# A change to a kernel

A Trainium2 kernel in raw Bass. Each change is traced through the code before it is run; then its result is given, and at the end why.

## The inputs

From the reference program:

~~~python
kernel_name = 'mk_decoder_postln_d1_seqx_r2_e54a83'
~~~

The reference program's inputs, by name, type and shape:

~~~text
x: float32 [2, 2048, 512]
ctx_512: float32 [2, 77, 256]
L0_attn_norm_w: float32 [512]
L0_attn_in_proj_w: float32 [6160, 512]
L0_attn_conv_w: float32 [5120, 4]
L0_attn_conv_b: float32 [5120]
L0_attn_dt_bias: float32 [16]
L0_attn_A_log: float32 [16]
L0_attn_D_skip: float32 [16]
L0_attn_gnorm_w: float32 [1024]
L0_attn_out_proj_w: float32 [512, 1024]
L0_xattn_Wq: float32 [512, 1024]
L0_xattn_Wk: float32 [256, 1024]
L0_xattn_Wv: float32 [256, 1024]
L0_xattn_Wo: float32 [1024, 512]
L0_xattn_bo: float32 [512]
L0_ffn_ln1_g: float32 [512]
L0_ffn_ln1_b: float32 [512]
L0_ffn_w1: float32 [2048, 512]
L0_ffn_b1: float32 [2048]
L0_ffn_ln2_g: float32 [2048]
L0_ffn_ln2_b: float32 [2048]
L0_ffn_w2: float32 [512, 2048]
L0_ffn_b2: float32 [512]
~~~

## The kernel

This version passes the check below. Parts that the changes do not touch are left out, as marked.

~~~python
from contextlib import ExitStack
import numpy as np
import concourse.bass as bass
from concourse import mybir
F32 = mybir.dt.float32
F16 = mybir.dt.float16
BF16 = mybir.dt.bfloat16
ALU = mybir.AluOpType
ACT = mybir.ActivationFunctionType
AX = mybir.AxisListType
P = 128
NC = 4
T = NC * P
DM = 512
KD = DM // P
DI = 1024
KI = DI // P
H = 16
HD = 64
G = 128
PAIRS = H // 2
TILES = 5
FILLS = TILES + 1
# ... lines 24 to 27 left out
WSCALE = 256.0
EPS = 1e-5
FAR = -3e38
SERIES = [1 / 13, 1 / 11, 1 / 9, 1 / 7, 1 / 5, 1 / 3]
def mixer(nc, x_d, norm_d, winT_d, conv_d, convb_d, dtb_d, alog_d, dskip_d, gnorm_d, woutT_d, cum_d, ecum_d, w_d, x1_d, B, NB):
    NBLK = B * NB
    N = NBLK * PAIRS
    ctx = ExitStack()
    with ctx:
# ... lines 37 to 40 left out
        bank = {n: ctx.enter_context(nc.psum_tensor("m_" + n, [P, 512], F32))
                for n in ("pj0", "pj1", "tp0", "tp1", "sc0", "sc1", "psY", "psI")}
        pj = [bank["pj0"], bank["pj1"]]
# ... lines 44 to 51 stand in the diff
        wolo = sb("wolo", [P, KI, DM], F16)
        xs = [sb(f"xs{i}", [P, 2, KD, T], F16) for i in range(2)]
        xin = sb("xin", [P, NC, DM])
        ybuf = sb("ybuf", [P, KI, T])
        yhl = sb("yhl", [P, 2, KI, T], F16)
# ... lines 57 to 71 left out
        cumB = sb("cumB", [P, 2, T])
        dec = sb("dec", [P, 2, T])
# ... lines 74 to 77 left out
        tabs = {n: sb(n, [P, H * NC]) for n in
                ("u", "nu", "nab", "rel", "v", "rc", "s1", "sq", "po", "a", "ws")}
        tabs["d2"] = tabs["nu"]
        both = {n: sb(n, [P, 2, H * NC]) for n in ("dt", "ncum", "w", "dl")}
        cumT = sb("cumT", [H * NC, P])
        ecumT = sb("ecumT", [H * NC, P])
        ident, tri, sfx, ones = (sb(n, [P, P]) for n in ("ident", "tri", "sfx", "ones"))
# ... lines 85 to 87 left out
        nw = sb("nw", [P, KD])
# ... lines 89 to 93 left out
        dsk = sb("dsk", [P, H])
        skip = sb("skip", [P, PAIRS])
        half = sb("half", [P, NC])
        ss, vr, rs, vr2, rs2, vr3, rs3 = (sb(n, [P, NC]) for n in ("ss", "vr", "rs", "vr2", "rs2", "vr3", "rs3"))
        st6 = sb("st6", [P, NC, 6])
# ... lines 99 to 107 stand in the diff
            if count > 0:
                eng.wait_ge(S[name], count)
        def per_head(t, it):
            at = it % PAIRS * 2 * NC
            return t[:, it // PAIRS % 2, at:at + 2 * NC].rearrange("p (h c) -> p c h", c=NC).unsqueeze(3).broadcast_to([P, NC, 2, HD])
        def chp(t):
            return t[:, :].rearrange("p (c h d) -> p c h d", c=NC, h=2)
        def column(name, it, h, c):
            at = it % PAIRS * 2 * NC + h * NC + c
            return both[name][:, it // PAIRS % 2, at:at + 1]
# ... lines 118 to 126 left out
        def split_matmul(eng, out, ahi, alo, bhi, blo, n):
            for k in range(n):
                eng.matmul(out, ahi(k), bhi(k), start=(k == 0), stop=False)
                eng.matmul(out, ahi(k), blo(k), start=False, stop=False)
                mm = eng.matmul(out, alo(k), bhi(k), start=False, stop=(k == n - 1))
            return mm
        block = ctx.enter_context(nc.Block())
        @block.sync
        def _(sp):
# ... lines 136 to 139 left out
            def stage_in(n):
                after(sp, "lo_cut", (n - 1) * FILLS)
                for t in range(FILLS):
                    col = col_of(n, t)
                    sp.dma_start(stage[n % 2][:, t, :].rearrange("p (k n) -> p k n", k=KD), win[:, :, col:col + P]).then_inc(S[f"staged{n % 2}"], 16)
            def stage_out(s):
                sp.wait_ge(S["lo_cut"], (PAIRS - 1 + s) * FILLS)
# ... lines 147 to 163 stand in the diff
            def spread_decay(it):
                after(sp, "yst", it * 2)
                for h in range(2):
                    at = (it % PAIRS * 2 + h) * NC
                    row = ecum_d[it // PAIRS % 2, at:at + NC, :].rearrange("r l -> (r l)")
                    sp.dma_start(ecB[h * HD:(h + 1) * HD, :], row.partition_broadcast(HD)).then_inc(S["ecum_in"], 16)
            def pass_cum(blk):
# ... lines 171 to 179 stand in the diff
            load_x(0)
            sp.dma_start(nw[:, :], norm_d).then_inc(S["const_in"], 16)
            sp.dma_start(stage_dt[:, :, :], win[:, :, DTCOL:NPROJ]).then_inc(S["dt_staged"], 16)
            for dst, src in ((cw[:, :, :], conv_d), (cb[:, :], convb_d), (gw[:, :], gnorm_d),
# ... lines 184 to 225 left out
        def _(pool):
# ... lines 227 to 250 left out
            def state(it):
                after(pool, "yi_full", it)
                after(pool, "h", it * 8)
                if it // PAIRS % NB == 0:
                    pool.memset(hc[:, 0, :], 0.0).then_inc(S["hc0"], 1)
                else:
                    pool.tensor_copy(hc[:, 0, :], hst[:, it % PAIRS, :]).then_inc(S["hc0"], 1)
            def select(it):
                pool.wait_ge(S["cum_in"], it * 16 + 16)
                square = cumB[:, :, :].rearrange("p h (c l) -> p (h c) l", c=NC)
                pool.affine_select(out=square, in_=square, compare_op=ALU.is_ge, fill=FAR, base=0,
                                   pattern=[[0, 2 * NC], [1, P]], channel_multiplier=-1).then_inc(S["masked"], 1)
# ... lines 263 to 275 left out
            def norm_power(blk, c):
                pool.wait_ge(S["ln_v"], blk * NC + c + 1)
                pool.tensor_tensor(rs3[:, c:c + 1], vr3[:, c:c + 1], half[:, 0:1], ALU.pow).then_inc(S["ln_r"], 1)
# ... lines 279 to 283 left out
            for it in range(N):
                blk, j = it // PAIRS, it % PAIRS
                n, more, ends = it + 1, it + 1 < N, j == 0 and blk > 0
                state(it)
                if more:
                    head(n, 0)
                if ends:
                    add_square(it - 1)
# ... lines 292 to 307 stand in the diff
                        head(n, 2)
                    if it:
                        add_square(it - 1)
                if more:
                    tail(n, 2)
                    head(n, 3)
                    tail(n, 3)
# ... lines 315 to 330 stand in the diff
                norm_power(NBLK - 1, c)
        @block.tensor
        def _(pe):
            def project(n, t):
                slot = n % 2
# ... lines 336 to 343 left out
                else:
                    pe.wait_ge(S["evac"], n * TILES + t - 1)
                if n < PAIRS:
# ... lines 347 to 380 stand in the diff
                for c in range(NC):
                    mm = pe.matmul(psI[:, c:c + 1], sqsum[:, c * P:(c + 1) * P], ones[:, 0:1], start=True, stop=True)
                mm.then_inc(S["ss_full"], 1)
# ... lines 384 to 406 stand in the diff
            sums(0)
            for t in range(3, FILLS):
                project(0, t)
            for it in range(N):
                blk, j = it // PAIRS, it % PAIRS
                X = xbc[it % 2]
                more, ends = it + 1 < N, j == 0 and blk > 0
                next_too = blk + 1 < NBLK
                def feat(t, c):
                    return X[:, t * T + c * P:t * T + (c + 1) * P]
                def turn(t, dst, full):
                    for c in range(NC):
                        tr = pe.transpose(dst[:, c * P:(c + 1) * P], feat(t, c), ident[:, :])
# ... lines 420 to 427 stand in the diff
                turn(1, tp[1], "b0T")
                if more:
                    project(it + 1, 0)
# ... lines 431 to 448 stand in the diff
                    mm.then_inc(S["sc_full"], 1)
                pe.wait_ge(S["b_evac"], it * 2 + 2)
                for c in range(NC):
                    for h in range(2):
                        mm = pe.matmul(tp[1][:, c * P + h * HD:c * P + (h + 1) * HD], bn[:, h, c * P:(c + 1) * P],
                                       xw[:, c * P + h * HD:c * P + (h + 1) * HD], start=True, stop=True)
                mm.then_inc(S["s_full"], 1)
                if ends:
                    spread_rstd(blk - 1)
# ... lines 458 to 499 stand in the diff
            spread_rstd(NBLK - 1)
            for c in range(NC):
                output(NBLK - 1, c)
        @block.scalar
        def _(act):
            def cut_high(n, t):
                slot = n % 2
# ... lines 507 to 513 stand in the diff
                act.activation(wohi[:, s * KD + k, :], stage[s][:, k, :], ACT.Copy, scale=gws[:, s * KD + k:s * KD + k + 1]).then_inc(S["hi_cut"], 1)
            def evac(n, t):
                g = n * TILES + t
                act.wait_ge(S["pj_full"], n * FILLS + t + 1)
                slot_free(act, n, t)
                after(act, "tail", g - 1 if t % 2 == 0 and t else (g if t == 0 else g - (2 if t == 1 else 1)))
                ch = tile_of(n, t)
                act.activation(raw[t % 2][:, CONV - 1:CONV - 1 + T], pj[t % 2][:, :], ACT.Copy, scale=1 / WSCALE)
                act.activation(xbc[n % 2][:, t * T:(t + 1) * T], pj[t % 2][:, :], ACT.Identity,
                               scale=cw3[:, ch:ch + 1], bias=cb[:, ch:ch + 1]).then_inc(S["evac"], 1)
            def silu(n, t):
                act.wait_ge(S[f"conv{t % 2}"], conv_step(n, t, CONV - 1))
                act.activation(xbc[n % 2][:, t * T:(t + 1) * T], xbc[n % 2][:, t * T:(t + 1) * T], ACT.Silu).then_inc(S["silu"], 1)
# ... lines 527 to 537 left out
                act.activation(sq[j % 2][:, :] if j else sqsum[:, :], ybuf[:, j, :], ACT.Square).then_inc(S["gsq"], 1)
            def turned_back(it, h):
# ... lines 540 to 552 stand in the diff
                for c in range(NC):
                    after(act, "sumsq", blk * NC + c)
                    act.activation(junk[:, :], xin[:, c, :], ACT.Square, accum_out=ss[:, c:c + 1]).then_inc(S["sumsq"], 1)
# ... lines 556 to 562 stand in the diff
                    act.wait_ge(S["lo_cut"], PAIRS * FILLS + 2 * KD)
                after(act, "o_full", blk * NC - NC + c + 1)
                act.activation(yhi[:, :, c * P:(c + 1) * P], ybuf[:, :, c * P:(c + 1) * P], ACT.Copy).then_inc(S["y_hi"], 1)
            def twice(blk):
                act.wait_ge(S["xr_in"], blk * 16 + 16)
                for c in range(NC):
                    act.activation(xr[:, c, :], xr[:, c, :], ACT.Copy, scale=2.0).then_inc(S["xr_two"], 1)
            def exp_u(blk):
# ... lines 571 to 582 stand in the diff
            act.wait_ge(S["const_in"], 7 * 16)
            for k in range(KD):
                x_high(0, k)
            for t in range(FILLS):
# ... lines 587 to 602 left out
            for it in range(N):
                blk, j = it // PAIRS, it % PAIRS
                n, more, ends = it + 1, it + 1 < N, j == 0 and blk > 0
                next_too = blk + 1 < NBLK
                cut = it + 2 if it + 2 < PAIRS else None
                gate_silu(it)
                silu(it, 4)
# ... lines 610 to 670 stand in the diff
                y_high(NBLK - 1, c)
        @block.vector
        def _(dve):
            def cut_low(n, t):
                slot = n % 2
                dve.wait_ge(S["hi_cut"], n * FILLS + t + 1)
                dve.scalar_tensor_tensor(out=wp[slot][:, t, 1].rearrange("p k n -> p (k n)"), in0=stage[slot][:, t, :], scalar=WSCALE,
                                         in1=wp[slot][:, t, 0].rearrange("p k n -> p (k n)"), op0=ALU.mult, op1=ALU.subtract).then_inc(S["lo_cut"], 1)
# ... lines 679 to 693 left out
            def convolved(n, t):
                for k in range(CONV - 1):
                    conv(n, t, k)
# ... lines 697 to 699 left out
            def scale_input(blk, c):
                dve.wait_ge(S["rstd"], blk + 1)
                dve.tensor_scalar(xin[:, c, :], xin[:, c, :], rs[:, c:c + 1], None, ALU.mult).then_inc(S["x_scaled"], 1)
# ... lines 703 to 716 stand in the diff
                dve.tensor_scalar(tabs["nu"][:, :], tabs["u"][:, :], -1.0, None, ALU.mult).then_inc(S["dt_chain"], 1)
                dve.tensor_scalar(tabs["rel"][:, :], tabs["u"][:, :], 0.0, None, ALU.max).then_inc(S["dt_chain"], 1)
            def dt_minus_abs(blk):
                behind(blk, 2)
                dve.tensor_tensor(tabs["nab"][:, :], tabs["u"][:, :], tabs["nu"][:, :], ALU.min).then_inc(S["dt_chain"], 1)
# ... lines 722 to 736 left out
            def dt_series(blk, i):
                behind(blk, 9 + i)
                dve.scalar_tensor_tensor(out=tabs["po"][:, :], in0=tabs["po"][:, :], scalar=SERIES[i], in1=tabs["sq"][:, :],
                                         op0=ALU.add, op1=ALU.mult).then_inc(S["dt_chain"], 1)
            def dt_log_half(blk):
                behind(blk, 9 + len(SERIES))
                dve.scalar_tensor_tensor(out=tabs["po"][:, :], in0=tabs["po"][:, :], scalar=1.0, in1=tabs["s1"][:, :],
                                         op0=ALU.add, op1=ALU.mult).then_inc(S["dt_chain"], 1)
            def dt_whole(blk):
                behind(blk, 10 + len(SERIES))
                dve.scalar_tensor_tensor(out=both["dt"][:, blk % 2, :], in0=tabs["po"][:, :], scalar=2.0, in1=tabs["rel"][:, :],
# ... lines 748 to 761 stand in the diff
                after(dve, "y_full", it)
                after(dve, "w_set", it // PAIRS + 1)
                for dst, by in ((xdt, "dt"), (xw, "w")):
                    dve.tensor_tensor(chp(dst), chp(tp[0]), per_head(both[by], it), ALU.mult).then_inc(S["scaled"], 1)
            def gate(it):
                dve.wait_ge(S["ysum"], it + 1)
# ... lines 768 to 774 stand in the diff
                if c == 0:
# ... lines 776 to 778 left out
                for h in range(2):
                    if c:
                        dve.wait_ge(S["h"], it * 8 + 2 * c + h - 1)
                    dst = hc[:, c + 1, h * HD:(h + 1) * HD] if c < NC - 1 else hst[:, it % PAIRS, h * HD:(h + 1) * HD]
                    dve.scalar_tensor_tensor(out=dst, in0=hc[:, c, h * HD:(h + 1) * HD], scalar=column("dl", it, h, c),
                                             in1=tp[1][:, c * P + h * HD:c * P + (h + 1) * HD], op0=ALU.mult, op1=ALU.add).then_inc(S["h"], 1)
            def inner(it):
                dve.wait_ge(S["y_full"], it + 1)
                after(dve, "ysum", it)
                dve.scalar_tensor_tensor(out=xD[:, :], in0=xbc[it % 2][:, 0:T], scalar=skip[:, it % PAIRS:it % PAIRS + 1], in1=psY[:, :],
                                         op0=ALU.mult, op1=ALU.add).then_inc(S["yst"], 1)
            def carried(it):
                dve.wait_ge(S["yi_full"], it + 1)
                dve.wait_ge(S["ecum_in"], it * 32 + 32)
                dve.tensor_tensor(yi[:, :], psI[:, :], ecB[:, :], ALU.mult).then_inc(S["yst"], 1)
            def gate_var(blk):
                dve.wait_ge(S["ss_full"], blk + 1)
                dve.tensor_scalar(vr2[:, :], psI[:, 0:NC], 1 / DI, EPS, ALU.mult, ALU.add).then_inc(S["gvar"], 1)
# ... lines 797 to 803 stand in the diff
                dve.tensor_tensor(ylo[:, :, part], ybuf[:, :, part], yhi[:, :, part], ALU.subtract).then_inc(S["y_lo"], 1)
            def add_input(blk, c):
# ... lines 806 to 816 left out
            def normalise(blk, c):
                dve.wait_ge(S["ln_r"], blk * NC + c + 1)
                dve.tensor_scalar(xr[:, c, :], xr[:, c, :], mv[:, c, 0:1], rs3[:, c:c + 1], ALU.subtract, ALU.mult).then_inc(S["ln_out"], 1)
# ... lines 820 to 851 left out
            dve.wait_ge(S["skip_set"], 2)
# ... lines 853 to 858 stand in the diff
                cut_low(1, t)
            for it in range(N):
                blk, j = it // PAIRS, it % PAIRS
                n, more, ends = it + 1, it + 1 < N, j == 0 and blk > 0
                last, next_too = j == PAIRS - 1, blk + 1 < NBLK
                cut = it + 2 if it + 2 < PAIRS else None
# ... lines 865 to 917 stand in the diff
                    continue
                if last and next_too:
# ... lines 920 to 969 stand in the diff
            scale_y(b, 0)
            scale_y(b, 1)
            y_low(b, 0)
# ... lines 973 to 982 left out
CHAIN = 9 + len(SERIES) + 3
M_CTX = 77
# ... lines 985 to 987 left out
KF = DF // P
PW = 2 * M_CTX
PER_BANK = 3
# ... lines 991 to 995 left out
def attention_ffn(nc, x1_d, ctxT_d, wq_d, wk_d, wv_d, wo_d, bo_d, g1_d, n1_d, w1T_d, b1_d, g2_d, n2_d, w2T_d, b2_d, out_d, B, NB):
# ... lines 997 to 999 left out
    with ctx:
        def sb(name, shape, dt=F32):
            return ctx.enter_context(nc.sbuf_tensor("a_" + name, shape, dt))
        bank = [ctx.enter_context(nc.psum_tensor(f"a_bank{i}", [P, 512], F32)) for i in range(8)]
# ... lines 1004 to 1010 left out
        KB = sb("KB", [P, B, PAIRS, PW])
        V = sb("V", [P, B, DI])
# ... lines 1013 to 1041 left out
        ident = sb("ident", [P, P])
        ident16 = sb("ident16", [P, P], BF16)
        ones = sb("ones", [P, P])
# ... lines 1045 to 1056 left out
        S = {n: ctx.enter_context(nc.semaphore("a_" + n)) for n in (
            "held rows_in ctx_in kv_in const_set q_in o_in w1_in0 w1_in1 w2_in0 w2_in1 hi_cut lo_cut absum abs_all wstep rounded wdone kfull vfull kput vput kzero "
            "xa_in0 xa_in1 x1b_set x2b_set pw_c pw_d pw_e pw_f g2_mul n2_add "
            "xT xhi xlo q_full q_put sc_full p_sub p_exp p_done pstep ptT ptput pv_full ohi olo wo_full "
            "cst x2_set dst_ hq_set hq_T hqT_put f1_full h1_set gelu est squared h_norm qst h2_set h2_T h2T_put f2_full fst_ out_set stored0 stored1").split()}
        def split_matmul(eng, out, a_hi, a_lo, b_hi, b_lo, n):
            for k in range(n):
                eng.matmul(out, a_hi(k), b_hi(k), start=(k == 0), stop=False)
                eng.matmul(out, a_hi(k), b_lo(k), start=False, stop=False)
                mm = eng.matmul(out, a_lo(k), b_hi(k), start=False, stop=(k == n - 1))
            return mm
# ... lines 1068 to 1532 left out
    ecum_d = nc.dram_tensor("ecums", [2, H * NC, P], F32, kind="Internal").ap()
    w_d = nc.dram_tensor("parts", [PAIRS, P, FILLS * 2 * KD * P], F16, kind="Internal").ap()
# ... lines 1535 to 1538 left out
def kernel(**inputs):
# ... lines 1540 to 1545 left out
    B, L, _ = inputs["x"].shape
# ... lines 1547 to 1568 left out
~~~

## The check

Each version is built for the chip and then run in the instruction-level simulator with its race detector on. The run must end, and the outputs must be finite and agree with the reference within bounds. A version can fail by a data race, a semaphore race, a deadlock, NaN or inf, wrong values, a read of memory that it has not written, or a refusal by the build. The simulator fills memory that was never written with NaN and refuses most reads of bytes that still belong to an earlier tile.

## Change 1, to the kernel above

~~~diff
--- before.py
+++ after.py
@@ -44,8 +44,9 @@
         tp = [bank["tp0"], bank["tp1"]]
         sc = [bank["sc0"], bank["sc1"]]
         psY, psI = bank["psY"], bank["psI"]
-        turned = tp + sc
-        made = [psY, sc[0], sc[1], sc[0]]
+        def turned(blk, k):
+            return sc[k % 2] if blk or k < 2 else tp[k % 2]
+        made = [sc[0], sc[1], psY, sc[0]]
         wp = [sb(f"wp{i}", [P, FILLS, 2, KD, P], F16) for i in range(2)]
         wdt = sb("wdt", [P, 2, KD, H], F16)
         wohi = sb("wohi", [P, KI, DM], F16)
@@ -99,9 +100,9 @@
         mv = sb("mv", [P, NC, 2])
         S = {n: sem("m_" + n) for n in (
             "held const_in const_set cw_set skip_set a_set neg_a dt_staged dt_cut_hi dt_cut_lo "
-            "staged0 staged1 hi_cut lo_cut w_out w_in0 w_in1 "
+            "staged0 staged1 hi_cut lo_cut w_out0 w_out1 w_in0 w_in1 "
             "x_in sumsq var rstd x_scaled xT_tr x_hi x_lo dt_full dt_chain v_exp tab_full tab_read tab_exp w_set "
-            "cum_out cum_in ecum_in h_zero "
+            "cum_out ecum_out cum_in ecum_in h_zero "
             "pj_full evac head tail conv0 conv1 silu z_silu xT b0T b1T b_evac sc_full s_full y_full yi_full exp masked scaled g h hc0 yst ysum "
             "gated gsq squared ss_full gvar grstd rs_full y_scaled y_hi y_lo xr_in xr_two o_full ln_a ln_st ln_ag ln_v ln_r ln_out stored").split()}
         def after(eng, name, count):
@@ -147,17 +148,18 @@
                 sp.dma_start(stage[s][:, 0:KD, :], wout[:, s]).then_inc(S[f"staged{s}"], 16)
             def keep_weights(n):
                 sp.wait_ge(S["lo_cut"], (n + 1) * FILLS)
-                sp.dma_start(w_d[n], wp[n % 2][:, :, :, :, :].rearrange("p i s k n -> p (i s k n)")).then_inc(S["w_out"], 16)
+                sp.dma_start(w_d[n], wp[n % 2][:, :, :, :, :].rearrange("p i s k n -> p (i s k n)")).then_inc(S[f"w_out{n % 2}"], 16)
             def load_weights(m):
                 sp.wait_ge(S["pj_full"], (m - 1) * FILLS)
                 if m < PAIRS + 2:
-                    sp.wait_ge(S["w_out"], 16 * PAIRS)
+                    for slot in range(2):
+                        sp.wait_ge(S[f"w_out{slot}"], 16 * PAIRS // 2)
                 sp.dma_start(wp[m % 2][:, :, :, :, :].rearrange("p i s k n -> p (i s k n)"), w_d[m % PAIRS]).then_inc(S[f"w_in{m % 2}"], 16)
             def load_x(blk):
                 after(sp, "xT_tr", blk * KD)
                 sp.dma_start(xin[:, :, :], rows(x_d, blk)).then_inc(S["x_in"], 16)
             def spread_cum(it):
-                after(sp, "exp", it)
+                after(sp, "exp", it * 2)
                 j = it % PAIRS
                 row = cum_d[it // PAIRS % 2, j * 2 * NC:(j + 1) * 2 * NC, :].rearrange("r l -> (r l)")
                 sp.dma_start(cumB[:, :, :].rearrange("p h t -> p (h t)"), row.partition_broadcast(P)).then_inc(S["cum_in"], 16)
@@ -171,9 +173,10 @@
                 sp.wait_ge(S["tab_read"], blk * 2 + 2)
                 sp.dma_start(cum_d[blk % 2], cumT[:, :]).then_inc(S["cum_out"], 16)
                 sp.wait_ge(S["tab_exp"], blk * 3 + 3)
-                sp.dma_start(ecum_d[blk % 2], ecumT[:, :]).then_inc(S["cum_out"], 16)
-                sp.wait_ge(S["cum_out"], blk * 32 + 32)
+                sp.dma_start(ecum_d[blk % 2], ecumT[:, :]).then_inc(S["ecum_out"], 16)
+                sp.wait_ge(S["cum_out"], blk * 16 + 16)
                 spread_cum(blk * PAIRS)
+                sp.wait_ge(S["ecum_out"], blk * 16 + 16)
             def store(blk, c):
                 sp.wait_ge(S["ln_out"], blk * NC + c + 1)
                 sp.dma_start(rows(x1_d, blk)[:, c, :], xr[:, c, :]).then_inc(S["stored"], 16)
@@ -292,16 +295,16 @@
                     if more:
                         tail(n, 0)
                         head(n, 1)
+                    select(it)
                     gate_power(blk - 1)
                     if more:
                         tail(n, 1)
                         head(n, 2)
-                    select(it)
                 else:
                     if more:
                         tail(n, 0)
                         head(n, 1)
-                        if j == PAIRS - 2 and blk + 1 < NBLK:
+                        if j == 3 and blk + 1 < NBLK:
                             input_power(blk + 1)
                         tail(n, 1)
                     if more:
@@ -315,16 +318,12 @@
                     head(n, 4)
                 if j < PAIRS - 1:
                     select(n)
-                if ends:
-                    norm_power(blk - 1, 0)
                 if more:
                     tail(n, 4)
-                if ends:
-                    norm_power(blk - 1, 1)
-                    norm_power(blk - 1, 2)
                 add_y(it)
                 if ends:
-                    norm_power(blk - 1, 3)
+                    for c in range(NC):
+                        norm_power(blk - 1, c)
             add_square(N - 1)
             gate_power(NBLK - 1)
             for c in range(NC):
@@ -347,34 +346,29 @@
                     pe.wait_ge(S["lo_cut"], n * FILLS + t + 1)
                 split_matmul(pe, pj[t % 2][:, :], lambda k: wp[slot][:, t, 0, k, :], lambda k: wp[slot][:, t, 1, k, :],
                              lambda k: x[:, 0, k, :], lambda k: x[:, 1, k, :], KD).then_inc(S["pj_full"], 1)
-            def turn_input(blk):
+            def turn_input(blk, k):
                 pe.wait_ge(S["x_scaled"], blk * NC + NC)
-                after(pe, "h", blk * PAIRS * 8 - 8)
-                after(pe, "g", blk * PAIRS * 2 - 2)
-                after(pe, "b_evac", blk * PAIRS * 2 - 2)
-                for k in range(KD):
-                    for c in range(NC):
-                        tr = pe.transpose(turned[k][:, c * P:(c + 1) * P], xin[:, c, k * P:(k + 1) * P], ident[:, :])
-                    tr.then_inc(S["xT_tr"], 1)
+                for c in range(NC):
+                    tr = pe.transpose(turned(blk, k)[:, c * P:(c + 1) * P], xin[:, c, k * P:(k + 1) * P], ident[:, :])
+                tr.then_inc(S["xT_tr"], 1)
             def dt_product(blk):
                 x = xs[blk % 2]
                 pe.wait_ge(S["x_lo"], blk * KD + KD)
                 if blk == 0:
                     pe.wait_ge(S["dt_cut_lo"], 1)
-                after(pe, "yst", blk * PAIRS * 2 - 2)
                 for c in range(NC):
                     part = slice(c * P, (c + 1) * P)
-                    mm = split_matmul(pe, psY[:, c * H:(c + 1) * H], lambda k: x[:, 0, k, part], lambda k: x[:, 1, k, part],
+                    mm = split_matmul(pe, sc[0][:, c * H:(c + 1) * H], lambda k: x[:, 0, k, part], lambda k: x[:, 1, k, part],
                                       lambda k: wdt[:, 0, k, :], lambda k: wdt[:, 1, k, :], KD)
                 mm.then_inc(S["dt_full"], 1)
             def sums(blk):
                 pe.wait_ge(S["dt_chain"], blk * CHAIN + CHAIN)
-                after(pe, "yst", blk * PAIRS * 2 - 2)
                 n = H * NC
-                pe.matmul(psI[:, 0:n], tri[:, :], tabs["a"][:, :], start=True, stop=True)
-                pe.matmul(psI[:, n:2 * n], sfx[:, :], tabs["a"][:, :], start=True, stop=True)
-                pe.matmul(psI[:, 2 * n:3 * n], ones[:, :], tabs["a"][:, :], start=True, stop=True)
-                pe.matmul(psI[0:n, 256:256 + P], tabs["a"][:, :], tri[:, :], start=True, stop=True).then_inc(S["tab_full"], 1)
+                pe.matmul(sc[0][:, 0:n], tri[:, :], tabs["a"][:, :], start=True, stop=True)
+                pe.matmul(sc[0][0:n, 256:256 + P], tabs["a"][:, :], tri[:, :], start=True, stop=True).then_inc(S["tab_full"], 1)
+                pe.matmul(sc[1][:, n:2 * n], sfx[:, :], tabs["a"][:, :], start=True, stop=True)
+                pe.matmul(sc[1][:, 2 * n:3 * n], ones[:, :], tabs["a"][:, :], start=True, stop=True)
+                pe.matmul(sc[1][0:n, 256:256 + P], tabs["a"][:, :], tri[:, :], start=True, stop=True).then_inc(S["tab_full"], 1)
             def sum_squares(blk):
                 pe.wait_ge(S["squared"], (blk + 1) * (PAIRS - 1))
                 pe.wait_ge(S["yst"], (blk + 1) * 2 * PAIRS)
@@ -384,23 +378,22 @@
             def spread_rstd(blk):
                 pe.wait_ge(S["grstd"], blk + 1)
                 for c in range(NC):
-                    mm = pe.matmul(psI[:, c * P:(c + 1) * P], rs2[:, c:c + 1].broadcast_to([P, P]), ident[:, :], start=True, stop=True)
+                    mm = pe.matmul(tp[0][:, c * P:(c + 1) * P], rs2[:, c:c + 1].broadcast_to([P, P]), ident[:, :], start=True, stop=True)
                 mm.then_inc(S["rs_full"], 1)
             def output(blk, c):
                 pe.wait_ge(S["y_lo"], blk * NC + c + 1)
-                if c == 0:
-                    pe.wait_ge(S["yst"], (blk + 1) * PAIRS * 2 - 1)
-                    if blk == 0:
-                        pe.wait_ge(S["lo_cut"], PAIRS * FILLS + 2 * KD)
-                if c == 1:
-                    pe.wait_ge(S["g"], (blk + 1) * PAIRS * 2 + (2 if blk + 1 < NBLK else 0))
+                if c == 0 and blk == 0:
+                    pe.wait_ge(S["lo_cut"], PAIRS * FILLS + 2 * KD)
+                if c == 2:
+                    pe.wait_ge(S["yst"], (blk + 1) * PAIRS * 2 + (1 if blk + 1 < NBLK else -1))
                 if c == 3:
-                    pe.wait_ge(S["ln_a"], blk * NC + 2)
+                    pe.wait_ge(S["ln_a"], blk * NC + 1)
                 part = slice(c * P, (c + 1) * P)
                 split_matmul(pe, made[c][:, :], lambda k: yhi[:, k, part], lambda k: ylo[:, k, part],
                              lambda k: wohi[:, k, :], lambda k: wolo[:, k, :], KI).then_inc(S["o_full"], 1)
             pe.wait_ge(S["const_set"], 8)
-            turn_input(0)
+            for k in range(KD):
+                turn_input(0, k)
             dt_product(0)
             for t in range(3):
                 project(0, t)
@@ -420,8 +413,8 @@
                     tr.then_inc(S[full], 1)
                 pe.wait_ge(S["silu"], it * TILES + 1)
                 after(pe, "b_evac", it * 2)
-                if j == PAIRS - 1 and next_too or it == 0:
-                    pe.wait_ge(S["x_lo"], (it + 1) // PAIRS * KD + KD)
+                if j == 1 and blk:
+                    pe.wait_ge(S["y_scaled"], blk * NC)
                 turn(0, tp[0], "xT")
                 pe.wait_ge(S["silu"], it * TILES + 2)
                 after(pe, "h", it * 8)
@@ -431,18 +424,21 @@
                 pe.wait_ge(S["scaled"], it * 2 + 2)
                 pe.wait_ge(S["silu"], it * TILES + 3)
                 turn(2, tp[0], "b1T")
-                if j == PAIRS - 1 and next_too:
-                    dt_product(blk + 1)
                 if more:
                     project(it + 1, 1)
                 if ends:
                     sum_squares(blk - 1)
                 pe.wait_ge(S["silu"], it * TILES + 5)
                 after(pe, "g", it * 2)
-                if ends:
-                    after(pe, "ln_a", blk * NC - NC)
+                if j == 0:
+                    pe.wait_ge(S["tab_read"], blk * 2 + 2)
+                    pe.wait_ge(S["tab_exp"], blk * 3 + 3)
                 if j == 1 and blk:
                     pe.wait_ge(S["ln_a"], blk * NC)
+                if j in (5, 6) and next_too:
+                    pe.wait_ge(S["x_lo"], (blk + 1) * KD + 2 * (j - 4))
+                if j == 7 and next_too:
+                    pe.wait_ge(S["dt_chain"], (blk + 1) * CHAIN + 1)
                 for h in range(2):
                     for c in range(NC):
                         mm = pe.matmul(sc[h][:, c * P:(c + 1) * P], feat(1 + h, c), feat(3 + h, c), start=True, stop=True)
@@ -458,42 +454,32 @@
                 if more:
                     project(it + 1, 2)
                     project(it + 1, 3)
-                if ends:
-                    output(blk - 1, 0)
-                    output(blk - 1, 1)
-                if j == PAIRS - 1 and next_too:
-                    sums(blk + 1)
                 pe.wait_ge(S["g"], it * 2 + 2)
-                after(pe, "yst", it * 2 - 1)
-                if ends:
-                    pe.wait_ge(S["ln_a"], (blk - 1) * NC + 1)
-                if j == PAIRS - 1 and next_too or it == 0:
-                    pe.wait_ge(S["dt_chain"], (it + 1) // PAIRS * CHAIN + CHAIN)
+                after(pe, "yst", it * 2)
                 for c in range(NC):
                     for h in range(2):
                         mm = pe.matmul(psY[h * HD:(h + 1) * HD, c * P:(c + 1) * P], xdt[:, c * P + h * HD:c * P + (h + 1) * HD],
                                        GM[:, h, c * P:(c + 1) * P], start=True, stop=True)
                 mm.then_inc(S["y_full"], 1)
-                if j == PAIRS - 2 and next_too:
-                    turn_input(blk + 1)
-                if more:
-                    project(it + 1, 4)
-                if ends:
-                    output(blk - 1, 2)
-                    output(blk - 1, 3)
                 pe.wait_ge(S["h"], it * 8 + 6)
                 pe.wait_ge(S["hc0"], it + 1)
-                after(pe, "yst", it * 2)
-                if j == PAIRS - 1 and next_too or it == 0:
-                    pe.wait_ge(S["tab_read"], (it + 1) // PAIRS * 2 + 2)
-                    pe.wait_ge(S["tab_exp"], (it + 1) // PAIRS * 3 + 3)
-                if ends:
-                    pe.wait_ge(S["y_scaled"], blk * NC)
                 for c in range(NC):
                     for h in range(2):
                         mm = pe.matmul(psI[h * HD:(h + 1) * HD, c * P:(c + 1) * P], hc[:, c, h * HD:(h + 1) * HD], feat(3 + h, c),
                                        start=True, stop=True)
                 mm.then_inc(S["yi_full"], 1)
+                if j in (4, 5) and next_too:
+                    turn_input(blk + 1, 2 * (j - 4))
+                    turn_input(blk + 1, 2 * (j - 4) + 1)
+                if j == 6 and next_too:
+                    dt_product(blk + 1)
+                if more:
+                    project(it + 1, 4)
+                if j == 7 and next_too:
+                    sums(blk + 1)
+                if ends:
+                    for c in range(NC):
+                        output(blk - 1, c)
                 if more:
                     project(it + 1, 5)
             sum_squares(NBLK - 1)
@@ -507,7 +493,7 @@
                 act.wait_ge(S[f"staged{slot}"], 16 * FILLS * (n // 2 + 1))
                 if n >= 2:
                     act.wait_ge(S["pj_full"], (n - 1) * FILLS)
-                    act.wait_ge(S["w_out"], (n - 1) * 16)
+                    act.wait_ge(S[f"w_out{slot}"], n // 2 * 16)
                 act.activation(wp[slot][:, t, 0].rearrange("p k n -> p (k n)"), stage[slot][:, t, :], ACT.Copy, scale=WSCALE).then_inc(S["hi_cut"], 1)
             def cut_out_high(s, k):
                 act.wait_ge(S[f"staged{s}"], 16 * FILLS * (PAIRS // 2) + 16)
@@ -540,13 +526,12 @@
                 act.wait_ge(S["b1T" if h else "b0T"], it + 1)
                 after(act, "s_full", it)
                 act.activation(bn[:, h, :], tp[1 - h][:, :], ACT.Copy).then_inc(S["b_evac"], 1)
-            def decay(it):
+            def decay(it, h):
                 act.wait_ge(S["masked"], it + 1)
                 act.wait_ge(S["tab_read"], it // PAIRS * 2 + 2)
-                after(act, "g", it * 2)
-                for h in range(2):
-                    for c in range(NC):
-                        ins = act.activation(dec[:, h, c * P:(c + 1) * P], cumB[:, h, c * P:(c + 1) * P], ACT.Exp, bias=column("ncum", it, h, c))
+                after(act, "g", it * 2 - 1 + h)
+                for c in range(NC):
+                    ins = act.activation(dec[:, h, c * P:(c + 1) * P], cumB[:, h, c * P:(c + 1) * P], ACT.Exp, bias=column("ncum", it, h, c))
                 ins.then_inc(S["exp"], 1)
             def input_squares(blk):
                 act.wait_ge(S["x_in"], blk * 16 + 16)
@@ -556,7 +541,7 @@
             def x_high(blk, k):
                 after(act, "pj_full", (blk - 1) * PAIRS * FILLS)
                 act.wait_ge(S["xT_tr"], blk * KD + k + 1)
-                act.activation(xs[blk % 2][:, 0, k, :], turned[k][:, :], ACT.Copy, scale=nw[:, k:k + 1]).then_inc(S["x_hi"], 1)
+                act.activation(xs[blk % 2][:, 0, k, :], turned(blk, k)[:, :], ACT.Copy, scale=nw[:, k:k + 1]).then_inc(S["x_hi"], 1)
             def y_high(blk, c):
                 act.wait_ge(S["y_scaled"], blk * NC + c + 1)
                 if blk == 0 and c == 0:
@@ -571,12 +556,12 @@
                 act.wait_ge(S["dt_chain"], blk * CHAIN + 4)
                 act.activation(tabs["v"][:, :], tabs["nab"][:, :], ACT.Exp).then_inc(S["v_exp"], 1)
             def exp_sums(blk):
-                act.wait_ge(S["tab_full"], blk + 1)
-                after(act, "cum_out", blk * 32)
+                act.wait_ge(S["tab_full"], blk * 2 + 2)
+                after(act, "ecum_out", blk * 16)
                 after(act, "w_set", blk)
-                act.activation(ecumT[:, :], psI[0:H * NC, 256:256 + P], ACT.Exp).then_inc(S["tab_exp"], 1)
                 for n, dst in enumerate((tabs["ws"][:, :], both["dl"][:, blk % 2, :])):
-                    act.activation(dst, psI[:, (n + 1) * H * NC:(n + 2) * H * NC], ACT.Exp).then_inc(S["tab_exp"], 1)
+                    act.activation(dst, sc[1][:, (n + 1) * H * NC:(n + 2) * H * NC], ACT.Exp).then_inc(S["tab_exp"], 1)
+                act.activation(ecumT[:, :], sc[1][0:H * NC, 256:256 + P], ACT.Exp).then_inc(S["tab_exp"], 1)
             input_squares(0)
             act.wait_ge(S["dt_staged"], 16)
             act.activation(wdt[:, 0], stage_dt[:, :, :], ACT.Copy, scale=WSCALE).then_inc(S["dt_cut_hi"], 1)
@@ -610,61 +595,64 @@
                 turned_back(it, 0)
                 if ends:
                     square(it - 1)
-                elif j < PAIRS - 1:
-                    decay(it)
-                if more:
-                    evac(n, 0)
-                turned_back(it, 1)
-                if more:
-                    evac(n, 1)
-                if ends:
-                    decay(it)
-                elif j == PAIRS - 1:
-                    decay(it)
-                    if next_too:
-                        exp_u(blk + 1)
-                if more:
-                    silu(n, 0)
                 if cut:
                     cut_high(cut, 0)
                     cut_high(cut, 1)
+                if more:
+                    evac(n, 0)
+                turned_back(it, 1)
+                if j == PAIRS - 1 and next_too:
+                    exp_u(blk + 1)
+                if ends:
+                    if more:
+                        evac(n, 1)
+                    decay(it, 0)
+                else:
+                    decay(it, 0)
+                    if more:
+                        evac(n, 1)
+                decay(it, 1)
+                if more:
+                    silu(n, 0)
                 if ends:
                     y_high(blk - 1, 0)
                 elif it:
                     square(it - 1)
+                if cut:
+                    cut_high(cut, 2)
                 if more:
                     evac(n, 2)
+                    silu(n, 1)
+                if cut:
+                    cut_high(cut, 3)
+                    cut_high(cut, 4)
+                if more:
+                    evac(n, 3)
                 if ends:
                     y_high(blk - 1, 1)
                 if more:
-                    silu(n, 1)
-                if cut:
-                    cut_high(cut, 2)
-                    cut_high(cut, 3)
-                if more:
-                    evac(n, 3)
                     silu(n, 2)
                 if cut:
-                    cut_high(cut, 4)
                     cut_high(cut, 5)
                 elif it < PAIRS:
                     for k in range(KD):
                         cut_out_high(it + 2 - PAIRS, k)
                 if ends:
                     y_high(blk - 1, 2)
-                if j == PAIRS - 2 and next_too:
-                    for k in range(KD):
-                        x_high(blk + 1, k)
+                if j in (4, 5) and next_too:
+                    x_high(blk + 1, 2 * (j - 4))
+                    x_high(blk + 1, 2 * (j - 4) + 1)
+                if more:
+                    evac(n, 4)
                 if j == PAIRS - 1 and next_too:
                     exp_sums(blk + 1)
+                if more:
+                    silu(n, 3)
                 if ends:
                     y_high(blk - 1, 3)
-                if more:
-                    evac(n, 4)
-                    silu(n, 3)
-                if j == 4:
+                if j == 3:
                     twice(blk)
-                if j == PAIRS - 3 and next_too:
+                if j == 2 and next_too:
                     input_squares(blk + 1)
             square(N - 1)
             for c in range(NC):
@@ -703,14 +691,14 @@
             def x_low(blk, k):
                 dve.wait_ge(S["x_hi"], blk * KD + k + 1)
                 x = xs[blk % 2]
-                dve.scalar_tensor_tensor(out=x[:, 1, k, :], in0=turned[k][:, :], scalar=nw[:, k:k + 1], in1=x[:, 0, k, :],
+                dve.scalar_tensor_tensor(out=x[:, 1, k, :], in0=turned(blk, k)[:, :], scalar=nw[:, k:k + 1], in1=x[:, 0, k, :],
                                          op0=ALU.mult, op1=ALU.subtract).then_inc(S["x_lo"], 1)
             def behind(blk, at):
                 dve.wait_ge(S["dt_chain"], blk * CHAIN + at)
             def dt_shift(blk):
                 dve.wait_ge(S["dt_full"], blk + 1)
                 dve.scalar_tensor_tensor(out=tabs["u"][:, :].rearrange("p (h c) -> p c h", c=NC),
-                                         in0=psY[:, 0:H * NC].rearrange("p (c h) -> p c h", c=NC), scalar=1 / WSCALE,
+                                         in0=sc[0][:, 0:H * NC].rearrange("p (c h) -> p c h", c=NC), scalar=1 / WSCALE,
                                          in1=dtb[:, :].unsqueeze(1).broadcast_to([P, NC, H]), op0=ALU.mult, op1=ALU.add).then_inc(S["dt_chain"], 1)
             def dt_negated(blk):
                 behind(blk, 1)
@@ -748,14 +736,16 @@
                                          op0=ALU.mult, op1=ALU.add).then_inc(S["dt_chain"], 1)
             def dt_times_a(blk):
                 behind(blk, 11 + len(SERIES))
-                after(dve, "tab_full", blk)
+                after(dve, "tab_full", blk * 2)
                 dve.tensor_tensor(tabs["a"][:, :].rearrange("p (h c) -> p h c", c=NC), both["dt"][:, blk % 2, :].rearrange("p (h c) -> p h c", c=NC),
                                   A[:, :].unsqueeze(2).broadcast_to([P, H, NC]), ALU.mult).then_inc(S["dt_chain"], 1)
             def read_sums(blk):
-                dve.wait_ge(S["tab_exp"], blk * 3 + 3)
-                after(dve, "cum_out", blk * 32)
-                dve.tensor_scalar(both["ncum"][:, blk % 2, :], psI[:, 0:H * NC], -1.0, None, ALU.mult).then_inc(S["tab_read"], 1)
-                dve.tensor_copy(cumT[:, :], psI[0:H * NC, 256:256 + P]).then_inc(S["tab_read"], 1)
+                dve.wait_ge(S["tab_full"], blk * 2 + 1)
+                after(dve, "cum_out", blk * 16)
+                dve.tensor_copy(cumT[:, :], sc[0][0:H * NC, 256:256 + P]).then_inc(S["tab_read"], 1)
+                dve.tensor_scalar(both["ncum"][:, blk % 2, :], sc[0][:, 0:H * NC], -1.0, None, ALU.mult).then_inc(S["tab_read"], 1)
+            def weigh_steps(blk):
+                dve.wait_ge(S["tab_exp"], blk * 3 + 1)
                 dve.tensor_tensor(both["w"][:, blk % 2, :], tabs["ws"][:, :], both["dt"][:, blk % 2, :], ALU.mult).then_inc(S["w_set"], 1)
             def scale_x(it):
                 dve.wait_ge(S["xT"], it + 1)
@@ -768,7 +758,7 @@
                 dve.wait_ge(S["z_silu"], it + 1)
                 dve.tensor_tensor(ybuf[:, it % PAIRS, :], ybuf[:, it % PAIRS, :], zb[it % 2][:, :], ALU.mult).then_inc(S["gated"], 1)
             def weigh(it, h):
-                dve.wait_ge(S["exp"], it + 1)
+                dve.wait_ge(S["exp"], it * 2 + h + 1)
                 dve.wait_ge(S["sc_full"], it * 2 + h + 1)
                 dve.tensor_tensor(GM[:, h, :], sc[h][:, :], dec[:, h, :], ALU.mult).then_inc(S["g"], 1)
             def state(it, c):
@@ -797,7 +787,7 @@
             def scale_y(blk, c):
                 part = ybuf[:, :, c * P:(c + 1) * P]
                 dve.wait_ge(S["rs_full"], blk + 1)
-                dve.tensor_tensor(part, part, psI[:, c * P:(c + 1) * P].unsqueeze(1).broadcast_to([P, KI, P]), ALU.mult).then_inc(S["y_scaled"], 1)
+                dve.tensor_tensor(part, part, tp[0][:, c * P:(c + 1) * P].unsqueeze(1).broadcast_to([P, KI, P]), ALU.mult).then_inc(S["y_scaled"], 1)
             def y_low(blk, c):
                 dve.wait_ge(S["y_hi"], blk * NC + c + 1)
                 part = slice(c * P, (c + 1) * P)
@@ -853,6 +843,7 @@
             convolved(0, 0)
             convolved(0, 1)
             read_sums(0)
+            weigh_steps(0)
             for t in range(2, TILES):
                 convolved(0, t)
             for t in range(FILLS):
@@ -865,53 +856,53 @@
                 scale_x(it)
                 if it:
                     gate(it - 1)
-                if j == PAIRS - 2 and next_too:
+                if j == 3 and next_too:
                     input_var(blk + 1)
+                if j == 4 and next_too:
+                    for c in range(NC):
+                        scale_input(blk + 1, c)
+                if j in (5, 6) and next_too:
+                    x_low(blk + 1, 2 * (j - 5))
+                    x_low(blk + 1, 2 * (j - 5) + 1)
+                if cut:
+                    cut_low(cut, 0)
+                    cut_low(cut, 1)
                 if more:
                     convolved(n, 0)
                 if ends:
                     gate_var(blk - 1)
-                if last and next_too:
-                    dt_shift(blk + 1)
-                    dt_negated(blk + 1)
-                    dt_minus_abs(blk + 1)
-                if more:
-                    conv(n, 1, 0)
-                    conv(n, 1, 1)
-                if j == PAIRS - 2 and next_too:
-                    scale_input(blk + 1, 0)
-                    scale_input(blk + 1, 1)
-                state(it, 0)
-                if more:
-                    conv(n, 1, 2)
-                if ends:
+                    if more:
+                        conv(n, 1, 0)
+                        conv(n, 1, 1)
+                    state(it, 0)
+                    if more:
+                        conv(n, 1, 2)
+                    state(it, 1)
                     scale_y(blk - 1, 0)
-                state(it, 1)
-                if ends:
+                    weigh(it, 0)
+                    state(it, 2)
+                    weigh(it, 1)
+                    state(it, 3)
                     scale_y(blk - 1, 1)
-                    state(it, 2)
-                    y_low(blk - 1, 0)
                     if more:
                         convolved(n, 2)
-                    weigh(it, 0)
-                    weigh(it, 1)
-                    state(it, 3)
-                    y_low(blk - 1, 1)
+                    y_low(blk - 1, 0)
+                    inner(it)
                     scale_y(blk - 1, 2)
                     if more:
                         convolved(n, 3)
-                    add_input(blk - 1, 0)
+                    y_low(blk - 1, 1)
+                    carried(it)
                     scale_y(blk - 1, 3)
                     y_low(blk - 1, 2)
-                    normalise(blk - 1, 0)
-                    inner(it)
-                    y_low(blk - 1, 3)
-                    add_input(blk - 1, 1)
                     if more:
                         convolved(n, 4)
+                    add_input(blk - 1, 0)
+                    y_low(blk - 1, 3)
+                    normalise(blk - 1, 0)
+                    add_input(blk - 1, 1)
+                    add_input(blk - 1, 2)
                     normalise(blk - 1, 1)
-                    add_input(blk - 1, 2)
-                    carried(it)
                     add_input(blk - 1, 3)
                     normalise(blk - 1, 2)
                     normalise(blk - 1, 3)
@@ -920,50 +911,56 @@
                     dt_v_plus_2(blk + 1)
                     dt_inverse(blk + 1)
                     dt_ratio(blk + 1)
+                if cut:
+                    cut_low(cut, 2)
                 weigh(it, 0)
-                state(it, 2)
                 if last and next_too:
                     dt_ratio_squared(blk + 1)
                     dt_series_start(blk + 1)
+                if more:
+                    conv(n, 1, 0)
+                    conv(n, 1, 1)
+                state(it, 0)
+                if more:
+                    conv(n, 1, 2)
+                state(it, 1)
                 weigh(it, 1)
+                state(it, 2)
+                if last and next_too:
+                    for i in range(2):
+                        dt_series(blk + 1, i)
                 state(it, 3)
-                if j == PAIRS - 2 and next_too:
-                    scale_input(blk + 1, 2)
-                    scale_input(blk + 1, 3)
                 if last and next_too:
-                    for i in range(len(SERIES)):
+                    for i in range(2, len(SERIES)):
                         dt_series(blk + 1, i)
                     dt_log_half(blk + 1)
                     dt_whole(blk + 1)
                     dt_times_a(blk + 1)
                 if cut:
-                    cut_low(cut, 0)
-                    cut_low(cut, 1)
-                if more:
-                    conv(n, 2, 0)
-                    conv(n, 2, 1)
+                    cut_low(cut, 3)
+                if more:
+                    convolved(n, 2)
                 inner(it)
-                if more:
-                    conv(n, 2, 2)
-                if last and next_too:
-                    read_sums(blk + 1)
-                if cut:
-                    cut_low(cut, 2)
-                    cut_low(cut, 3)
-                if more:
-                    convolved(n, 3)
                 if cut:
                     cut_low(cut, 4)
+                if more:
+                    convolved(n, 3)
+                carried(it)
+                if cut:
                     cut_low(cut, 5)
                 elif it < PAIRS:
                     for k in range(KD):
                         cut_out_low(it + 2 - PAIRS, k)
-                if j == PAIRS - 2 and next_too:
-                    for k in range(KD):
-                        x_low(blk + 1, k)
-                carried(it)
+                if j == 6 and next_too:
+                    dt_shift(blk + 1)
+                    dt_negated(blk + 1)
+                    dt_minus_abs(blk + 1)
+                if last and next_too:
+                    read_sums(blk + 1)
                 if more:
                     convolved(n, 4)
+                if last and next_too:
+                    weigh_steps(blk + 1)
             gate(N - 1)
             b = NBLK - 1
             gate_var(b)
~~~

### Trace

1. The hunks, in order.
- `turned` becomes a function: block 0 uses sc0, sc1, tp0, tp1; later blocks use sc0 and sc1 only. `made` becomes sc0, sc1, psY, sc0.
- `w_out` is split by slot, and `ecum_out` is split from `cum_out`.
- SP: `spread_cum` waits `exp` at `it * 2`; `pass_cum` waits on two semaphores.
- Pool: `select(it)` goes before `gate_power`; `input_power` moves to j == 3; every `norm_power` now follows `add_y(it)`.
- PE: `turn_input` is split over j = 4, 5; `dt_product` (sc0) moves to j = 6; `sums` (sc0, sc1) stays at j = 7, now after `project(it + 1, 4)`; `spread_rstd` uses tp0; outputs follow `project(it + 1, 4)`.
- ACT: `decay(it, h)` is split; `cut_high`, `evac`, `y_high`, `twice` and `input_squares` move; `exp_sums` reads sc1.
- DVE: `read_sums` is split from `weigh_steps`; `scale_y` reads tp0; the block-end order is rebuilt, with `carried(it)` earlier.

2. Weights. Does `n // 2 * 16` cover the copy of the slot's previous weights? For n = 2, `w_out0` >= 16 is `keep_weights(0)`. For n = 3, `w_out1` >= 16 is `keep_weights(1)`. For n = 7, `w_out1` >= 48 is copies 1, 3, 5. `load_weights` needs 64 on each slot: four DMAs of 16. Copy n + 2 cannot start before the cuts that waited for copy n, so two DMAs never share a semaphore in flight. Closed.

3. Input transposes. At j = 4 PE has waited `g` >= it*2+2, so both `weigh` reads of sc0 and sc1 are over when `turn_input(blk+1, 0)` and `(…, 1)` write. ACT reads them in `x_high` at j = 4, DVE in `x_low` at j = 5. PE's next sc write at j = 5 waits `x_lo` at (blk+1)*4 + 2; at j = 6 it waits + 4. `x_low` of k waits `x_hi` of k, and ACT is then on the other bank. In block 0, `dt_product(0)` waits `x_lo` 4 before sc0 is overwritten, and that wait also precedes the first turn into tp0. Closed.

4. dt and sums. `dt_product(blk+1)` writes sc0 at j = 6; `dt_shift` reads it; PE waits `dt_chain` at (blk+1)*CHAIN + 1 at j = 7. `sums` comes after `g` of j = 7. `tab_full` reaches 2*blk+1 after the sc0 pair and 2*blk+2 after the sc1 trio. DVE reads only sc0 and ACT only sc1, so there is no bank collision. The next sc write waits `tab_read` blk*2+2 and `tab_exp` blk*3+3. Closed.

5. `dl`. `weigh_steps` waits only `tab_exp` at blk*3+1, which is `ws`. Can `state` read `dl` before ACT writes it? PE waits `tab_exp` blk*3+3 at j = 0 before the score matmuls, and `s_full` is incremented after them. The waits of `state` for c == 0 are left out; its operand tp1 is what `s_full` announces. No fault is printed.

6. Decay. `decay(it, 0)` waits `g` >= it*2-1, i.e. `weigh(it-1, 0)`; h = 1 waits it*2. `weigh` waits `exp` it*2+h+1. `spread_cum` waits `exp` it*2, both halves of the previous pair. These counts agree.

7. tp0 and psI at a block end. `spread_rstd` writes tp0 after PE waited `b_evac` it*2+2, so b1T has been read. The next tp0 write, at j = 1, waits `y_scaled` blk*NC. psI holds the square sums until `gate_var`; the carried matmul waits `h` it*8+6, and those `state` instructions follow `gate_var` on DVE. ScalarE and VectorE queues are strict FIFO, as the Trainium skill's PSUM page states. Closed.

8. Outputs. `output(0)` and `output(1)` write sc0 and sc1 after `g`. `output(2)` writes psY after `yst` (b+1)*16+1, which is `inner(it)`; for the last block the count is 16*NBLK-1, its last `inner`. `output(3)` reuses sc0 after `ln_a` b*4+1. At j = 1 PE waits `ln_a` blk*NC before the sc writes and, later, psY. Closed.

9. Cycles at a block end. Pool: `tail(n,0)`, `head(n,1)`, `select(it)`, `gate_power`. ACT issues `evac(n,0)` before decay, so `tail(n,0)` and then `head(n,1)` are fed. PE's `spread_rstd` then lets `scale_y(0)` go, and ACT's `y_high(0)` precedes `evac(n,2)`. `project(n,4)` precedes the outputs, so `evac(n,4)` and `convolved(n,4)` do not need `o_full`. No cycle is printed. The SP loop that places `keep_weights`, `load_x` and the xr load is left out, so the earlier `cut_high`, `input_squares` and `twice` cannot be closed.

10. `ybuf` at a block end. `scale_y`, `y_high` and `y_low` of blk-1 touch `ybuf[:, :, part]` for all eight k, k = 0 included. `add_y(it)` at j = 0 supplies the sum that `gate(it)` multiplies in `ybuf[:, it % PAIRS, :]`, slice 0. What holds it back? Its inputs are `xD` from `inner` and `yi` from `carried`, counted by `yst` it*2+2.
Before, DVE issued `y_low(blk - 1, 3)` and only later `carried(it)`. So `yst` it*2+2 implied that the last `y_low` had finished, and through `y_hi` also `y_high(3)`.
Now DVE issues `y_low(1)`, `carried(it)`, `scale_y(3)`, `y_low(2)`, `convolved(n,4)`, `add_input(0)`, `y_low(3)`. `yst` no longer implies either of the last two lows.

11. Do pool's neighbours restore the order? `tail(n, 4)` comes before `add_y(it)`. It does not cover `y_low(3)`, which DVE issues after `add_input(0)`, nor `y_high(3)`, which ACT issues after `silu(n,3)`. The old pool order also put `norm_power(blk-1, 0)` to `(…, 2)` before `add_y`; with today's DVE order, waiting `ln_v` of chunk 1 would still have covered `y_low(3)`, since `add_input(1)` follows it. The diff moves these three behind `add_y(it)`, where `(…, 3)` already stood.

12. With blk = 1, it = 8: pool may write slice 0 once `yst` is 18 and `tail(n, 4)` has been issued. Meanwhile DVE waits in `add_input(0)` for the first `output`, a chain of 24 matmuls, and `y_low(0, 3)` still has to read `ybuf[:, 0, 384:512]`. The pool write and that read are unordered. The body of `add_y` is left out, so a `y_lo` wait in it cannot be excluded. The passing order did not need one, and the diff adds none.

13. Weighing. Banks and counts in steps 2 to 8 agree. The place met first is the `ybuf` slice-0 write by `add_y` against `y_high(3)` and `y_low(3)`, which lost both orders that protected it. It needs NBLK > 1, which the many `next_too` changes presume. A hang from the unseen SP order ranks below it. The forecast is a data race in SBUF, held with moderate confidence because the waits of `add_y` are not printed.

Verdict before the run: it fails with a data race (chance of passing: 40 in 100).

### Result

The version passed the check. It also gave the right result on a Trainium2 chip.

## Why change 1 passed

A near version failed with a data race:

~~~text
PsumBankConflict: PSUM bank conflict (core 0): DVE READ(m_sc0) and the earlier Activation READ(m_sc0) both use PSUM bank 4, partitions 0-31, and nothing orders them: the earlier instruction is Activation instruction #27 and engine DVE is only synchronized with Activation instructions through #21.
Prior Instruction I-13939 : ACT Activation out=[dt.float32@m_ecumT_set:[[128, 64], [1, 128]]] in=[dt.float32@m_sc0_set+256:[[512, 64], [1, 128]], 0, 1, 0] func=ActivationFunctionType.Exp  update:S[m_tab_exp]++1
[cut]
~~~

From that version to this one (the hunks that bear on the fault; 3 others are left out):

~~~diff
--- before.py
+++ after.py
@@ -365,7 +366,8 @@
                 n = H * NC
                 pe.matmul(sc[0][:, 0:n], tri[:, :], tabs["a"][:, :], start=True, stop=True)
-                pe.matmul(sc[0][:, n:2 * n], sfx[:, :], tabs["a"][:, :], start=True, stop=True)
-                pe.matmul(sc[0][:, 2 * n:3 * n], ones[:, :], tabs["a"][:, :], start=True, stop=True)
                 pe.matmul(sc[0][0:n, 256:256 + P], tabs["a"][:, :], tri[:, :], start=True, stop=True).then_inc(S["tab_full"], 1)
+                pe.matmul(sc[1][:, n:2 * n], sfx[:, :], tabs["a"][:, :], start=True, stop=True)
+                pe.matmul(sc[1][:, 2 * n:3 * n], ones[:, :], tabs["a"][:, :], start=True, stop=True)
+                pe.matmul(sc[1][0:n, 256:256 + P], tabs["a"][:, :], tri[:, :], start=True, stop=True).then_inc(S["tab_full"], 1)
             def sum_squares(blk):
                 pe.wait_ge(S["squared"], (blk + 1) * (PAIRS - 1))
@@ -555,10 +557,10 @@
                 act.activation(tabs["v"][:, :], tabs["nab"][:, :], ACT.Exp).then_inc(S["v_exp"], 1)
             def exp_sums(blk):
-                act.wait_ge(S["tab_full"], blk + 1)
+                act.wait_ge(S["tab_full"], blk * 2 + 2)
                 after(act, "ecum_out", blk * 16)
                 after(act, "w_set", blk)
                 for n, dst in enumerate((tabs["ws"][:, :], both["dl"][:, blk % 2, :])):
-                    act.activation(dst, sc[0][:, (n + 1) * H * NC:(n + 2) * H * NC], ACT.Exp).then_inc(S["tab_exp"], 1)
-                act.activation(ecumT[:, :], sc[0][0:H * NC, 256:256 + P], ACT.Exp).then_inc(S["tab_exp"], 1)
+                    act.activation(dst, sc[1][:, (n + 1) * H * NC:(n + 2) * H * NC], ACT.Exp).then_inc(S["tab_exp"], 1)
+                act.activation(ecumT[:, :], sc[1][0:H * NC, 256:256 + P], ACT.Exp).then_inc(S["tab_exp"], 1)
             input_squares(0)
             act.wait_ge(S["dt_staged"], 16)
@@ -735,9 +737,9 @@
             def dt_times_a(blk):
                 behind(blk, 11 + len(SERIES))
-                after(dve, "tab_full", blk)
+                after(dve, "tab_full", blk * 2)
                 dve.tensor_tensor(tabs["a"][:, :].rearrange("p (h c) -> p h c", c=NC), both["dt"][:, blk % 2, :].rearrange("p (h c) -> p h c", c=NC),
                                   A[:, :].unsqueeze(2).broadcast_to([P, H, NC]), ALU.mult).then_inc(S["dt_chain"], 1)
             def read_sums(blk):
-                dve.wait_ge(S["tab_full"], blk + 1)
+                dve.wait_ge(S["tab_full"], blk * 2 + 1)
                 after(dve, "cum_out", blk * 16)
                 dve.tensor_copy(cumT[:, :], sc[0][0:H * NC, 256:256 + P]).then_inc(S["tab_read"], 1)
~~~

The place that broke in the near version is the table step, run once for every block including block 0, where two engines read PSUM results of `sums` with nothing between them. In the near version every product lay in `sc[0]`: `exp_sums` read it on ScalarE and `read_sums` on VectorE, both released by the same `tab_full` count. The message shows that pair: an Activation read of `m_sc0` at +256 into `m_ecumT_set`, and a DVE read of `m_sc0`, bank 4, partitions 0-31, unordered. The rule comes from the message and from the Trainium skill's PSUM page: two engines on one bank and quadrant collide, reads against reads included.

This version writes `sc[1][:, n:2 * n]`, `sc[1][:, 2 * n:3 * n]` and a second copy of the transposed sums, `sc[1][0:n, 256:256 + P]`. ACT reads only `sc[1]`, DVE only `sc[0]`. `read_sums` waits `blk * 2 + 1`, met after PE's last matmul into sc0, so PE's work in sc1 is in another bank. `exp_sums` waits `blk * 2 + 2`. The next writes wait for `tab_read` at `blk * 2 + 2` and `tab_exp` at `blk * 3 + 3`. Splitting `w_out` by slot separates consecutive weight copies; no message shown tests that part.

The trace in hindsight. Steps 10 and 11 read the printed order correctly: `yst` no longer implies `y_low(3)`, and `tail(n, 4)` does not imply it. Steps 12 and 13 went wrong. They took the write of ybuf slice 0 to be unordered with `y_low(3)`, and step 13 forecast a race from it, while the body of `add_y` was not printed. "The passing order did not need one" agrees with the printed order but is no evidence: that an older order sufficed does not show that no wait stood there. The run reports no such race; which line orders the pair is not printed. The printed code supported only an open question there, not a verdict.

Step 4 was right and names the separation that the near version lacked. Step 2's claim that two DMAs never share a semaphore in flight holds for copies n and n + 2: the cuts for n + 2 wait for copy n, and `keep_weights(n + 2)` waits for `lo_cut` behind those cuts.

Step 11's remark that `add_input(1)` follows `y_low(3)` matches the printed DVE order, but `norm_power` no longer precedes `add_y(it)`, so it orders nothing there.

To carry over. When PSUM results are handed to ScalarE and VectorE together, check that each engine's reads lie in different banks or quadrants, or that a wait separates them. When a reordering removes an implied order, leave the finding open if the body of the instruction's helper is not printed.
